# A change to a kernel

A Trainium2 kernel in Tile for eight cores. Each change is traced through the code before it is run; then its result is given, and at the end why.

## The kernel

This version passes the check below.

~~~python
import math
import ml_dtypes
import numpy as np
import concourse.bass as bass
import concourse.tile as tile
from concourse import mybir
from concourse.libnrt import (
    PhysicalAddress,
    get_dma_mask_from_physical,
    logical_to_physical_core_id,
)
BF = mybir.dt.bfloat16
F32 = mybir.dt.float32
U32 = mybir.dt.uint32
ALU = mybir.AluOpType
ACT = mybir.ActivationFunctionType
ET = mybir.EngineType
CORES = ("core_a", "core_b", "hbm")
NE = 12
KS = 3
ND = 32
def input_shard_spec():
    return {"L0_attn_hidden_states": (CORES, None, None)}
def _consts():
    bf = ml_dtypes.bfloat16
    p = np.arange(128)
    ident = np.eye(128, dtype=np.float32)
    cm = np.eye(256, dtype=np.float32) - 1.0 / 256.0
    cm = cm.reshape(2, 128, 256).transpose(1, 0, 2).reshape(128, 512)
    mask = np.where(p[None, :] > p[:, None], -1e30, 0.0).astype(np.float32)
    iota = np.tile(np.arange(NE, dtype=np.float32) / 64.0, (128, 2))
    mats = np.concatenate([ident, mask, cm, iota], axis=1).astype(bf)
    inv_freq = (np.float32(32.0) ** (-np.arange(0, 256, 2, dtype=np.float32) / np.float32(256))).astype(np.float32)
    ang = (np.arange(512, dtype=np.float32)[None, :] * inv_freq[:, None]).astype(np.float32)
    rope = np.concatenate([np.cos(ang), np.sin(ang)], axis=1).astype(bf)
    return mats, rope
def kernel(tc, ins, outs):
    nc = tc.nc
    out = outs[0]
    g = {k.replace("L0_attn_", "").replace("L0_ffn_", ""): v[(slice(None),) * len(v.shape)]
         for k, v in ins.items()}
    x = g["hidden_states"].flatten_outer_dims()
    mats_np, rope_np = _consts()
    mats_d = nc.inline_tensor(mats_np, name="mats")
    rope_d = nc.inline_tensor(rope_np, name="ropetab")
    with (
        tc.sbuf_pool(name="cst", bufs=1) as cst,
        tc.psum_pool(name="pmm", bufs=3) as pmm,
        tc.psum_pool(name="pacc", bufs=1) as pacc,
        tc.psum_pool(name="pwarm", bufs=1) as pwarm,
        tc.manual_schedule(),
    ):
        def sb(shape, dt, name):
            return cst.tile(shape, dt, name=name)
        def bank(name):
            return pmm.tile([128, 512], F32, name=name, tag="mm")
        def abank(k, name, shape=(128, 512), dt=F32):
            return pacc.tile(list(shape), dt, name=name, tag="a%d" % k)
        mm = nc.tensor.matmul
        xt = sb([128, 2, 512], BF, "xt")
        wqkt = sb([128, 2, 2, 256], BF, "wqkt")
        wt = [sb([128, 2, NE * 256], BF, "wt%d" % li) for li in range(2)]
        mats = sb([128, 792], BF, "mats_sb")
        rope = sb([128, 2, 512], BF, "rope_sb")
        wb = sb([128, 2, 17], BF, "wb")
        fc2n = sb([128, 2, 49], BF, "fc2n")
        u_sb = sb([36, 64], BF, "u_sb")
        pw = sb([64, 256], BF, "pw")
        b2 = sb([128, 256], BF, "b2sb")
        warm = sb([128, 512], BF, "warm")
        nc.vector.memset(warm[:], 0.0)
        nc.vector.memset(wb[:, 0], 0.0)
        nc.vector.memset(wb[:, 1], 1.0)
        nc.vector.memset(fc2n[:], 0.0)
        nc.vector.memset(b2[:], 0.0)
        nc.sync.dma_start_transpose(out=xt[:], in_=x[:, :])
        nc.sync.dma_start_transpose(out=wqkt[:, 0], in_=g["Wq"][:, :])
        nc.sync.dma_start_transpose(out=wqkt[:, 1], in_=g["Wk"][:, :])
        for li in range(2):
            w_flat = g["W%d" % (li + 1)].flatten_outer_dims()
            for r0 in range(0, NE * 256, 1536):
                nc.sync.dma_start_transpose(out=wt[li][:, :, r0:r0 + 1536], in_=w_flat[r0:r0 + 1536, :])
        with nc.allow_non_contiguous_dma(reason="tiny columns"):
            nc.scalar.dma_start(out=mats[:], in_=mats_d[:, :])
            for k in range(3):
                nc.scalar.dma_start(out=u_sb[k * 12:(k + 1) * 12, :], in_=g["U%d" % (k + 1)][:, :])
            nc.scalar.preload_act_table_set("natural_log_exp_and_others")
            nc.scalar.dma_start(out=rope[:], in_=rope_d[:, :].rearrange("p (a t) -> p a t", a=2))
            nc.gpsimd.dma_start(out=pw[:], in_=g["P_w"][:, :])
            nc.gpsimd.dma_start(out=fc2n[:, :, 0:16], in_=g["fc2_w"].rearrange("(c p) j -> p c j", p=128))
            nc.gpsimd.dma_start(
                out=fc2n[:, :, 16:17], in_=g["fc2_b"][:].rearrange("(c p o) -> p c o", p=128, o=1))
            nc.gpsimd.dma_start(out=wb[:, 0, 0:16], in_=g["fc1_w"].rearrange("j o -> o j").to_broadcast([128, 16]))
            nc.gpsimd.dma_start(out=wb[:, 1, 0:16], in_=g["fc1_b"][:].unsqueeze(0).to_broadcast([128, 16]))
            nc.gpsimd.dma_start(out=b2[24:36, :], in_=g["b2"][:, :])
        ident = mats[:, 0:128]
        maskn = mats[:, 128:256]
        cm = mats[:, 256:768].rearrange("p (c d) -> p c d", c=2)
        iota = mats[0:1, 768:792]
        ones1 = sb([128, 1], BF, "ones1")
        nc.vector.memset(ones1[:], 1.0)
        onesr = sb([128, 1], BF, "onesr")
        nc.vector.memset(onesr[:], 1.0)
        nc.vector.memset(onesr[0:ND, :], 0.0)
        ones256 = sb([128, 1], BF, "ones256")
        nc.vector.memset(ones256[:], 1.0 / 256.0)
        mhalf = sb([128, 4], F32, "mhalf")
        nc.vector.memset(mhalf[:], -0.5)
        lnc = sb([128, 3], F32, "lnc")
        nc.vector.memset(lnc[:, 0:1], 1e-5 * 2.0 ** -64)
        nc.vector.memset(lnc[:, 1:2], -32.0 * math.log(2.0))
        nc.vector.memset(lnc[:, 2:3], 32.0 * math.log(2.0))
        recv = [sb([128, 7, 256], BF, "recv%d" % i) for i in range(4)]
        wps = pwarm.tile([128, 512], F32, name="wps", tag="w")
        def busy(k, dst=None):
            dst = dst or wps
            for _ in range(k):
                mm(dst[:], lhsT=warm[:, 0:128], rhs=warm[:], start=True, stop=True)
        busy(9)
        pmean = sb([64, 1], F32, "pmean")
        pchi = sb([64, 256], BF, "pchi")
        pclo = sb([64, 256], BF, "pclo")
        nc.vector.reduce_sum(pmean[:], pw[:], axis=mybir.AxisListType.X)
        nc.vector.tensor_scalar_mul(pmean[:], pmean[:], 1.0 / 256.0)
        nc.vector.tensor_scalar(out=pchi[:], in0=pw[:], scalar1=pmean[:], scalar2=None, op0=ALU.subtract)
        nc.vector.scalar_tensor_tensor(out=pclo[:], in0=pw[:], scalar=pmean[:], in1=pchi[:],
                                       op0=ALU.subtract, op1=ALU.subtract)
        ut_ps = abank(0, "ut_ps", (128, 1024), BF)
        nc.tensor.transpose(ut_ps[0:64, 0:36], u_sb[:], mats[0:36, 0:36])
        ut = sb([64, 36], BF, "ut")
        nc.vector.tensor_copy(ut[:], ut_ps[0:64, 0:36])
        gps = abank(0, "g_ps")
        for c in range(2):
            for k, p_ in enumerate((pchi, pclo)):
                mm(gps[:, c * 36:(c + 1) * 36], lhsT=p_[:, c * 128:(c + 1) * 128], rhs=ut[:],
                   start=(c == 0 and k == 0), stop=(c == 1 and k == 1))
        ghi = sb([128, 2, 36], BF, "ghi")
        glo = sb([128, 2, 36], BF, "glo")
        gv = gps[:, 0:72].rearrange("p (c k) -> p c k", c=2)
        nc.vector.tensor_copy(ghi[:], gv)
        nc.vector.tensor_sub(glo[:], gv, ghi[:])
        nc.vector.tensor_copy(fc2n[:, :, 32:49], fc2n[:, :, 0:17])
        iotaf = sb([1, 24], F32, "iotaf")
        nc.vector.tensor_scalar_add(iotaf[:], iota, 512.0 - ND)
        GRP = ((0, 1), (1, 3))
        TS = [slice(i0 * 128, (i0 + T) * 128) for i0, T in GRP]
        NT = [T * 128 for _, T in GRP]
        rqk = sb([128, 2, 2, 512], BF, "rqk")
        o_sb = sb([128, 4], F32, "o_sb")
        qk = [sb([128, 2, 2, n], BF, "qk%d" % h) for h, n in enumerate(NT)]
        m1 = [sb([128, 4, n], BF, "m1%d" % h) for h, n in enumerate(NT)]
        m2 = [sb([128, 4, n], BF, "m2%d" % h) for h, n in enumerate(NT)]
        def qk_mm(h):
            n, ts = NT[h], TS[h]
            ps = None
            for oc in range(2):
                for a in range(2):
                    if h == 1:
                        ps = abank(3, "qk_ps") if oc + a == 0 else bank("qk_ps")
                    elif ps is None:
                        ps = abank(1, "qkA_ps")
                    k = 0 if h == 1 else oc * 2 + a
                    o = ps[:, k * n:(k + 1) * n]
                    for dc in range(2):
                        mm(o, lhsT=wqkt[:, a, dc, oc * 128:(oc + 1) * 128], rhs=xt[:, dc, ts],
                           start=(dc == 0), stop=(dc == 1))
                    if h == 1:
                        nc.scalar.copy(qk[h][:, oc, a], o)
            if h == 0:
                nc.scalar.copy(qk[h][:], ps[:].rearrange("p (b a t) -> p b a t", a=2, b=2))
        def rope_mul(h, b, k, eng):
            n, ts = NT[h], TS[h]
            s = slice(2 * b, 2 * b + 2)
            for m in ((m1, m2)[k],):
                eng.tensor_mul(m[h][:, s], qk[h][:, b], rope[:, k, ts].unsqueeze(1).to_broadcast([128, 2, n]))
        def rope_add(h):
            nc.vector.tensor_sub(rqk[:, 0, :, TS[h]], m1[h][:, 0:2], m2[h][:, 2:4])
            nc.vector.tensor_add(rqk[:, 1, :, TS[h]], m1[h][:, 2:4], m2[h][:, 0:2])
        def scores(i):
            ps = abank(3, "s_ps") if i == 3 else bank("s_ps")
            n = (i + 1) * 128
            for dh in range(2):
                mm(ps[:, 0:n], lhsT=rqk[:, dh, 0, i * 128:n], rhs=rqk[:, dh, 1, 0:n],
                   start=(dh == 0), stop=False)
            mm(ps[:, i * 128:n], lhsT=ident, rhs=maskn, start=False, stop=True)
            return ps
        def expsum(i, ps):
            n = (i + 1) * 128
            junk = cst.tile([128, 512], BF, name="junk", tag="junk", bufs=2)
            nc.scalar.activation(out=junk[:, 0:n], in_=ps[:, 0:n], func=ACT.Exp, scale=1.0 / 16.0,
                                 accum_out=o_sb[:, i:i + 1])
        qk_mm(0)
        qk_mm(1)
        V, P = nc.vector, nc.gpsimd
        for b in range(2):
            for k in range(2):
                rope_mul(0, b, k, V)
        rope_add(0)
        fps = abank(2, "f_ps")
        for c in range(2):
            mm(fps[0:49, 0:256], lhsT=fc2n[:, c, :], rhs=cm[:, c, :], start=(c == 0), stop=(c == 1))
        hps = abank(0, "h_ps")
        for c in range(2):
            for k, g_ in enumerate((ghi, glo)):
                mm(hps[0:49, 0:36], lhsT=fc2n[:, c, :], rhs=g_[:, c, :],
                   start=(c == 0 and k == 0), stop=(c == 1 and k == 1))
        s0 = scores(0)
        expsum(0, s0)
        busy(1)
        fhi = sb([49, 256], BF, "fhi")
        flo = sb([49, 256], BF, "flo")
        hhi = sb([49, 36], BF, "hhi")
        hlo = sb([49, 36], BF, "hlo")
        nc.scalar.copy(fhi[:], fps[0:49, 0:256])
        nc.vector.tensor_copy(hhi[:], hps[0:49, 0:36])
        nc.vector.tensor_sub(hlo[:], hps[0:49, 0:36], hhi[:])
        rope_mul(1, 0, 1, P)
        rope_mul(1, 0, 0, V)
        class R:
            pass
        rs_ = []
        uh = sb([128, 2, 512], BF, "uch")
        for h in range(2):
            r = R()
            T, n = GRP[h][1], NT[h]
            r.T, r.n, r.i0 = T, n, GRP[h][0]
            r.r32 = sb([128, T, 17], F32, "r32_%d" % h)
            r.rhl = sb([128, T, 49], BF, "rhl%d" % h)
            nc.gpsimd.memset(r.rhl[:], 0.0)
            r.rt = sb([49, n], BF, "rt%d" % h)
            r.sq = sb([128, 2, n], BF, "sq%d" % h)
            r.uh = uh[:, :, TS[h]]
            r.ve = sb([128, T], F32, "ve%d" % h)
            r.eps = sb([128, T], F32, "eps%d" % h)
            r.ln = sb([128, T], F32, "ln%d" % h)
            r.sc = sb([128, T, 3], F32, "sc%d" % h)
            r.rstd = r.sc[:, :, 0]
            G = 3 * T
            r.m8 = sb([128, G, 8], F32, "m8_%d" % h)
            r.dm = sb([128, G, 12], F32, "dm%d" % h)
            r.mk = sb([128, G, 12], BF, "mk%d" % h)
            r.ssum = sb([128, G], F32, "ssum%d" % h)
            r.cw = sb([128, T, 36], BF, "c_%d" % h)
            rs_.append(r)
        def z_x(h):
            r = rs_[h]
            r.zp = abank(1 + h, "z_ps%d" % h)
            for t in range(r.T):
                tk = slice((r.i0 + t) * 128, (r.i0 + t + 1) * 128)
                for c in range(2):
                    for k, g_ in enumerate((ghi, glo)):
                        mm(r.zp[:, t * 36:(t + 1) * 36], lhsT=xt[:, c, tk], rhs=g_[:, c, :],
                           start=(t == 0 and c == 0 and k == 0), stop=False)
        def uc_x(h):
            r = rs_[h]
            if h == 0:
                b = r.ucb = abank(0, "uc_ps0")
                r.uc = [b[:, 0:128], b[:, 128:256]]
            else:
                r.uc = [abank(k, "uc_ps%d" % (k + 1))[:, 0:r.n] for k in range(2)]
            for c in range(2):
                for dc in range(2):
                    mm(r.uc[c], lhsT=cm[:, dc, c * 128:(c + 1) * 128], rhs=xt[:, dc, TS[h]],
                       start=(dc == 0 and (h == 1 or c == 0)), stop=False)
        def hid(h, t):
            r = rs_[h]
            i = r.i0 + t
            nc.vector.scalar_tensor_tensor(out=r.r32[:, t], in0=wb[:, 0], scalar=o_sb[:, i:i + 1],
                                           in1=wb[:, 1], op0=ALU.mult, op1=ALU.add)
        def hid_hi(h):
            r = rs_[h]
            nc.vector.tensor_scalar_max(r.rhl[:, :, 0:17], r.r32[:], 0.0)
        def hid_lo(h):
            r = rs_[h]
            nc.vector.scalar_tensor_tensor(out=r.rhl[:, :, 32:49], in0=r.r32[:], scalar=0.0,
                                           in1=r.rhl[:, :, 0:17], op0=ALU.max, op1=ALU.subtract)
            r.tps = pmm.tile([128, 1024], BF, name="rt_ps", tag="mm")
            for t in range(r.T):
                nc.tensor.transpose(r.tps[0:49, t * 128:(t + 1) * 128], r.rhl[:, t], ident)
        def hid_copy(h):
            r = rs_[h]
            nc.scalar.copy(r.rt[:], r.tps[0:49, 0:r.n])
        def z_r(h):
            r = rs_[h]
            for k, h_ in enumerate((hhi, hlo)):
                for t in range(r.T):
                    mm(r.zp[:, t * 36:(t + 1) * 36], lhsT=r.rt[:, t * 128:(t + 1) * 128], rhs=h_[:],
                       start=False, stop=(k == 1 and t == r.T - 1))
        def uc_r(h):
            r = rs_[h]
            for c in range(2):
                cs = slice(c * 128, (c + 1) * 128)
                mm(r.uc[c], lhsT=fhi[:, cs], rhs=r.rt[:], start=False, stop=False)
                mm(r.uc[c], lhsT=flo[:, cs], rhs=r.rt[:], start=False, stop=(h == 1 or c == 1))
        def uc_copy(h):
            r = rs_[h]
            nc.scalar.copy(r.uh, r.ucb[:, 0:256].rearrange("p (c t) -> p c t", c=2))
            nc.scalar.activation(out=r.sq[:], in_=r.uh, func=ACT.Square)
        def uc_copy_act(h):
            r = rs_[h]
            for c in range(2):
                nc.scalar.copy(uh[:, c, TS[h]], r.uc[c])
        def square_dve(h):
            r = rs_[h]
            for c in range(2):
                nc.vector.tensor_mul(r.sq[:, c], uh[:, c, TS[h]], uh[:, c, TS[h]])
        def var(h):
            r = rs_[h]
            r.var = wps if h else abank(3, "var_ps")
            for t in range(r.T):
                for c in range(2):
                    mm(r.var[:, t:t + 1], lhsT=r.sq[:, c, t * 128:(t + 1) * 128], rhs=ones256[:],
                       start=(t == 0 and c == 0), stop=(t == r.T - 1 and c == 1))
        def rstd(h):
            r = rs_[h]
            if h == 1:
                nc.scalar.activation(out=r.ln[:], in_=r.var[:, 0:r.T], func=ACT.Ln, bias=lnc[:, 0:1],
                                     scale=2.0 ** -64)
                nc.scalar.activation(out=r.rstd, in_=r.ln[:], func=ACT.Exp, scale=-0.5, bias=lnc[:, 1:2])
                nc.scalar.activation(out=r.sc[:, :, 1:3], in_=r.ln[:].unsqueeze(2).to_broadcast([128, r.T, 2]),
                                     func=ACT.Exp, scale=0.5, bias=lnc[:, 2:3])
                return
            nc.vector.tensor_scalar_add(r.ve[:], r.var[:, 0:r.T], 1e-5)
            nc.gpsimd.tensor_tensor(out=r.rstd, in0=r.ve[:], in1=mhalf[:, 0:r.T], op=ALU.pow)
        def top3(h):
            r = rs_[h]
            G = 3 * r.T
            zv = r.zp[:, 0:36 * r.T].rearrange("p (s e) -> p s e", s=G)
            for s in range(G):
                nc.vector.max(out=r.m8[:, s, :], in_=r.zp[:, s * 12:(s + 1) * 12])
            nc.vector.tensor_tensor(out=r.mk[:], in0=zv, in1=r.m8[:, :, 2:3].to_broadcast([128, G, 12]),
                                    op=ALU.is_lt)
            nc.vector.tensor_sub(r.dm[:], zv, r.m8[:, :, 0:1].to_broadcast([128, G, 12]))
        def mask(h):
            r = rs_[h]
            nc.vector.scalar_tensor_tensor(out=r.dm[:], in0=r.mk[:], scalar=-1e30, in1=r.dm[:],
                                           op0=ALU.mult, op1=ALU.add)
        def scale_exp(h):
            r = rs_[h]
            if h == 0:
                nc.scalar.activation(out=r.dm[:], in_=r.dm[:], func=ACT.Exp, scale=r.sc[:, 0, 0:1])
                return
            dmt = r.dm[:].rearrange("p (t s) e -> p t (s e)", t=r.T)
            nc.vector.tensor_mul(dmt, dmt, r.rstd.unsqueeze(2).to_broadcast([128, r.T, 36]))
            nc.scalar.activation(out=r.dm[:], in_=r.dm[:], func=ACT.Exp)
        def std(h):
            r = rs_[h]
            nc.vector.tensor_mul(r.sc[:, :, 1:3], r.ve[:].unsqueeze(2).to_broadcast([128, r.T, 2]),
                                 r.sc[:, :, 0:1].to_broadcast([128, r.T, 2]))
            nc.vector.tensor_scalar_mul(r.eps[:], r.ve[:], 1e-5)
        def weights_steps(h):
            r = rs_[h]
            T = r.T
            sv = r.ssum[:].rearrange("p (t s) -> p t s", t=T)
            return [
                lambda: nc.vector.reduce_sum(r.ssum[:], r.dm[:], axis=mybir.AxisListType.X),
                lambda: nc.vector.reciprocal(r.ssum[:], r.ssum[:]),
                lambda: nc.vector.tensor_mul(sv, sv, r.sc[:]),
                lambda: nc.vector.tensor_mul(
                    r.cw[:].rearrange("p t (s e) -> p t s e", s=3),
                    r.dm[:].rearrange("p (t s) e -> p t s e", t=T),
                    sv.unsqueeze(3).to_broadcast([128, T, 3, 12])),
            ]
        key = sb([1, 24], F32, "key")
        k8 = sb([1, 2, 8], F32, "k8")
        pk = sb([1, 24], U32, "pk")
        def count():
            cps = bank("cnt_ps")
            for t in range(4):
                r, k = (rs_[1], 3 * (t - 1)) if t else (rs_[0], 0)
                mm(cps[0:1, 0:24], lhsT=(ones1 if t else onesr)[:],
                   rhs=r.mk[:, k:k + 2, :].rearrange("p s e -> p (s e)"), start=(t == 0), stop=(t == 3))
            return cps
        def rank_steps(cps):
            def idx_(k):
                return lambda: nc.vector.max_index(out=pk[:, k * KS:k * KS + 8], in_max=k8[:, k, :],
                                                   in_values=key[:, k * 12:(k + 1) * 12])
            def top_(k):
                return lambda: nc.vector.max(out=k8[:, k, :], in_=key[:, k * 12:(k + 1) * 12])
            return [
                lambda: nc.vector.tensor_sub(key[:], iotaf[:], cps[0:1, 0:24]),
                top_(0), top_(1), idx_(0), idx_(1),
                lambda: nc.vector.tensor_tensor(out=pk[:, 2 * KS:2 * KS + 1], in0=k8[:, 0, KS:KS + 1],
                                                in1=k8[:, 1, KS:KS + 1], op=ALU.max),
            ]
        why = "indices of the 12-wide maxima are below 12, and a count is at most 512 tokens"
        def load(n0, n1, engines, top):
            return nc.values_load_multi_w_load_instructions(
                pk[0:1, n0:n1], engines=engines, min_val=0, max_val=top,
                skip_runtime_bounds_check_because=why)[1]
        def cw_bcast(t, col):
            c = rs_[1].cw[:, t - 1, col] if t else rs_[0].cw[:, 0, col]
            return c.to_broadcast([128, 128])
        diag = [sb([ND, NE, ND], BF, "diag%d" % k) for k in range(2)]
        yTs = sb([128, 2, 512], BF, "yTs")
        nc.gpsimd.memset(yTs[:, :, ND:128], 0.0)
        onesD = sb([ND, 128], BF, "onesD")
        nc.gpsimd.memset(onesD[:], 1.0)
        def diagD():
            sh = [ND, NE, ND]
            for k, eng in enumerate((nc.vector, nc.gpsimd)):
                eng.tensor_mul(diag[k][:], rs_[0].cw[0:ND, 0, k * NE:(k + 1) * NE].unsqueeze(2).to_broadcast(sh),
                               mats[0:ND, 0:ND].unsqueeze(1).to_broadcast(sh))
        def cbD(k, dst, copy):
            ps = bank("cbD_ps")
            mm(ps[:, 0:NE * ND], lhsT=onesD[:], rhs=diag[k][:].rearrange("p e t -> p (e t)"),
               start=True, stop=True)
            copy(dst[:], ps[:, 0:NE * ND].rearrange("p (e t) -> p e t", e=NE))
        def one(c):
            return slice(c, c + 1)
        cT = sb([128, 512], BF, "cT")
        nc.gpsimd.memset(cT[:], 0.0)
        def scaled(dst, src, cb, eng=None):
            sh = list(dst.shape)
            (eng or nc.vector).tensor_mul(dst, src.unsqueeze(1).to_broadcast(sh), cb.unsqueeze(2).to_broadcast(sh))
        def ffn1(acc, t, xe, ks, experts, first, last):
            for k, e in zip(ks, experts):
                for hc in range(2):
                    for dc in range(2):
                        w0 = e * 256 + hc * 128
                        lhs = wt[0][:, dc, w0:w0 + 128] if isinstance(e, int) else wt[0][:, dc, bass.ds(w0, 128)]
                        mm(acc[:, hc, t], lhsT=lhs, rhs=xe(k, dc),
                           start=(k == first and dc == 0 and hc == 0), stop=(k == last and dc == 1 and hc == 1))
        def residual(t, first=True):
            for c in range(2):
                mm(y[t][:, c * 128:(c + 1) * 128], lhsT=uh[:, c, t * 128:(t + 1) * 128], rhs=ident,
                   start=(first and c == 0), stop=False)
        def bias(t):
            mm(y[t], lhsT=cT[:, t * 128:(t + 1) * 128], rhs=b2[:], start=False, stop=False)
        def ffn2(t, ii):
            for k, e in enumerate(ii):
                for hc in range(2):
                    mm(y[t], lhsT=he[:, k, hc, t * 128:(t + 1) * 128], rhs=wt[1][:, hc, bass.ds(e * 256, 256)],
                       start=False, stop=(k == KS - 1 and hc == 1))
        lns = {}
        yns = []
        for i in range(4):
            lns[i] = (sb([128, 6], F32, "st%d" % i), sb([128, 2], F32, "mv%d" % i), sb([128, 2], F32, "rs%d" % i))
            yns.append(sb([128, 256], BF, "yn%d" % i))
        def eps_(i):
            return rs_[1].eps[:, i - 1:i] if i else rs_[0].eps[:]
        def ln2_stats(i, y):
            st, mv, rs = lns[i]
            nc.vector.bn_stats(out=st[:], in_=y)
            nc.vector.bn_aggr(out=mv[:], in_=st[:])
        def ln2_pow(i):
            _, mv, rs = lns[i]
            nc.gpsimd.tensor_add(rs[:, 1:2], mv[:, 1:2], eps_(i))
            nc.gpsimd.tensor_tensor(out=rs[:, 0:1], in0=rs[:, 1:2], in1=mhalf[:, 0:1], op=ALU.pow)
        def ln2_sqrt(i):
            _, mv, rs = lns[i]
            nc.scalar.activation(out=rs[:, 0:1], in_=mv[:, 1:2], func=ACT.Sqrt, bias=eps_(i))
        def ln2_scale(i):
            _, mv, rs = lns[i]
            nc.vector.tensor_scalar(out=rs[:, 1:2], in0=mv[:, 0:1], scalar1=rs[:, 0:1], scalar2=-1.0,
                                    op0=ALU.mult, op1=ALU.mult)
        def ln2_out(i, y):
            rs = lns[i][2]
            nc.scalar.activation(out=yns[i][:], in_=y, func=ACT.Identity, scale=rs[:, 0:1], bias=rs[:, 1:2])
        def ln2_apply(i, y):
            _, mv, rs = lns[i]
            if i:
                nc.vector.reciprocal(rs[:, 0:1], rs[:, 0:1])
            nc.vector.tensor_scalar(out=yns[i][:], in0=y, scalar1=mv[:, 0:1], scalar2=rs[:, 0:1],
                                    op0=ALU.subtract, op1=ALU.mult)
        def exchange(yns):
            for arm in tc.SwitchCoreId([ET.Pool, ET.SP]):
                rank_ = arm.logical % 8
                base = arm.logical - rank_
                for i, yn in enumerate(yns):
                    rows = slice(i * 128, (i + 1) * 128)
                    if rank_ == 0:
                        nc.gpsimd.dma_start(out=out[0, rows, :], in_=yn[:])
                        cc.wait_entry_barrier(synchronizes=[recv[i][:]])
                        total = 0
                        for r in range(1, 8):
                            sp = logical_to_physical_core_id(base + r, arm.node_id_4)
                            total += get_dma_mask_from_physical(sp, arm.pa.phys).bit_count()
                        cc.wait_inc(cc.sems[i], total, acquire=[recv[i][:]])
                        nc.sync.dma_start(out=out[1:8, rows, :].rearrange("r p d -> p r d"), in_=recv[i][:])
                    else:
                        tp = logical_to_physical_core_id(base, arm.node_id_4)
                        pa = PhysicalAddress.from_phys(tp, node_id=arm.node_id_4)
                        cc.remote_dma(
                            recv[i][:, rank_ - 1, :], yn[:], remote_sem=cc.sems[i],
                            pid=pa.pnc, routing_id=pa.rid,
                            dma_engine_mask=get_dma_mask_from_physical(arm.pa.phys, tp))
        cbD1 = sb([128, NE, ND], BF, "cbD1")
        cbD2 = sb([128, NE, ND], BF, "cbD2")
        xeD = sb([128, NE, 2, ND], BF, "xeD")
        heD = sb([128, NE, 2, ND], BF, "heD")
        hTD = sb([128, 2, ND], BF, "hTD")
        cb1 = sb([128, KS + NE, 512], BF, "cb1")
        cb2 = sb([128, KS + NE, 512], BF, "cb2")
        xe = sb([128, KS + NE, 2, 512], BF, "xe")
        he = sb([128, KS + NE, 2, 512], BF, "he")
        hT = sb([128, 2, 512], BF, "hT")
        nc.gpsimd.memset(he[:, :, :, 0:ND], 0.0)
        z_x(0)
        uc_x(0)
        busy(3)
        hid(0, 0)
        rope_mul(1, 1, 0, V)
        hid_hi(0)
        hid_lo(0)
        hid_copy(0)
        rope_mul(1, 1, 1, V)
        nc.vector.tensor_sub(flo[:], fps[0:49, 0:256], fhi[:])
        z_x(1)
        z_r(0)
        uc_r(0)
        uc_copy(0)
        busy(2)
        rope_add(1)
        top3(0)
        mask(0)
        sps = [scores(1)]
        var(0)
        rstd(0)
        sps += [scores(2), scores(3)]
        expsum(1, sps[0])
        expsum(2, sps[1])
        scale_exp(0)
        expsum(3, sps[2])
        hid(1, 0)
        hid(1, 1)
        std(0)
        ws = weights_steps(0)
        for f in ws[:-1]:
            f()
        hid(1, 2)
        ws[-1]()
        uc_x(1)
        busy(1)
        hid_hi(1)
        hid_lo(1)
        diagD()
        hid_copy(1)
        cbD(0, cbD1, V.tensor_copy)
        cbD(1, cbD2, nc.scalar.copy)
        scaled(xeD[:], uh[:, :, 0:ND], cbD1[:], nc.gpsimd)
        accD = abank(2, "accD")[:, 0:2 * ND].rearrange("p (c t) -> p c t", c=2)
        def ffn1D(es):
            ffn1(accD, slice(0, ND), lambda k, dc: xeD[:, k, dc], es, es, 0, NE - 1)
        z_r(1)
        uc_r(1)
        r = rs_[1]
        for c in range(2):
            nc.scalar.activation(out=r.sq[:, c], in_=r.uc[c], func=ACT.Square)
        nc.scalar.copy(uh[:, 0, TS[1]], r.uc[0])
        busy(1)
        top3(1)
        var(1)
        cps = count()
        rstd(1)
        ffn1D(range(NE))
        rk = rank_steps(cps)
        mask(1)
        nc.vector.tensor_copy(uh[:, 1, TS[1]], r.uc[1])
        rk[0]()
        nc.vector.tensor_scalar(out=r.eps[:], in0=r.var[:, 0:r.T], scalar1=1e-5, scalar2=1e-5,
                                op0=ALU.add, op1=ALU.mult)
        scale_exp(1)
        for f in rk[1:-1]:
            f()
        y = [pwarm.tile([128, 512], F32, name="y0", tag="w")[:, 0:256], abank(3, "y1")[:, 0:256]]
        accs = [abank(1, "acc0"), None]
        nc.scalar.preload_act_table_set("gelu_and_others")
        coll = tc.collective(replica_groups=[list(range(8))], shared_outs=[r_[:] for r_ in recv], sems=4)
        with coll as cc:
            idx = load(0, 2 * KS, [ET.PE], NE - 1)
            idx, idx2 = idx[:KS], idx[KS:]
            SEG = [slice(ND, 256), slice(256, 512)]
            def tk(t):
                return slice(t * 128, (t + 1) * 128)
            def tx(t):
                return slice(ND, 128) if t == 0 else tk(t)
            def av(h):
                n = SEG[h].stop - SEG[h].start
                return accs[h][:, 0:2 * n].rearrange("p (c t) -> p c t", c=2)
            def gelu(h):
                nc.scalar.activation(out=hT[:, :, SEG[h]], in_=av(h), func=ACT.Gelu)
            def f1(h, k0, k1):
                t = SEG[h]
                ffn1(av(h), slice(0, t.stop - t.start), lambda k, dc: xe[:, k, dc, t], range(k0, k1), idx[k0:k1],
                     0, KS - 1)
            def cb_mm(ii, t, name):
                ps = bank(name)
                for k, i in enumerate(ii):
                    mm(ps[:, tk(k)], lhsT=cw_bcast(t, bass.ds(i, 1)), rhs=ident, start=True, stop=True)
                return ps
            def cb_copy(dst, t, ps):
                nc.scalar.copy(dst[:, 0:KS, tk(t)], ps[:, 0:KS * 128].rearrange("p (k t) -> p k t", k=KS))
            def xes(t, k0, k1):
                scaled(xe[:, k0:k1, :, t], uh[:, :, t], cb1[:, k0:k1, t])
            def hes(t, k0, k1, eng=None):
                scaled(he[:, k0:k1, :, t], hT[:, :, t], cb2[:, k0:k1, t], eng)
            def y_all(t, last):
                for c in range(2):
                    mm(y[t][:, tk(c)], lhsT=yTs[:, c, tk(t)], rhs=ident, start=False, stop=(last and c == 1))
            def first_stats():
                nc.vector.bn_stats(out=lns[0][0][:], in_=y[0])
                nc.vector.bn_aggr(out=lns[0][1][:], in_=lns[0][0][:])
            idx2w = [i + 12 for i in idx2]
            residual(0)
            residual(1)
            ps = [cb_mm(idx, 0, "cb1_ps")]
            ws = weights_steps(1)
            ws[0]()
            rk[-1]()
            for f in ws[1:]:
                f()
            ps += [cb_mm(idx, t, "cb1_ps") for t in range(1, 3)]
            more = load(2 * KS, 2 * KS + 1, [ET.PE, ET.Activation, ET.DVE], 1)[0]
            nc.scalar.activation(out=hTD[:], in_=accD, func=ACT.Gelu)
            scaled(heD[:], hTD[:], cbD2[:])
            cb_copy(cb1, 0, ps[0])
            xes(tx(0), 0, KS)
            cb_copy(cb1, 1, ps[1])
            xes(tx(1), 0, KS)
            cb_copy(cb1, 2, ps[2])
            xes(tx(2), 0, KS)
            yTp = abank(0, "yTp")
            for e in range(NE):
                for oc in range(2):
                    for hc in range(2):
                        w0 = e * 256 + oc * 128
                        mm(yTp[:, oc * ND:(oc + 1) * ND], lhsT=wt[1][:, hc, w0:w0 + 128], rhs=heD[:, e, hc],
                           start=(e == 0 and oc == 0 and hc == 0), stop=(e == NE - 1 and oc == 1 and hc == 1))
            cb_copy(cb1, 3, cb_mm(idx, 3, "cb1_ps"))
            cb_copy(cb2, 0, cb_mm(idx2w, 0, "cb2_ps"))
            f1(0, 0, KS)
            nc.vector.tensor_copy(yTs[:, :, 0:ND], yTp[:, 0:2 * ND].rearrange("p (c t) -> p c t", c=2))
            xes(tx(3), 0, KS)
            ctp = pmm.tile([128, 1024], BF, name="cT_ps", tag="mm")
            for t in range(4):
                nc.tensor.transpose(ctp[0:36, tk(t)], (rs_[1].cw[:, t - 1] if t else rs_[0].cw[:, 0]), ident)
            ps = [cb_mm(idx2w, t, "cb2_ps") for t in range(1, 3)]
            gelu(0)
            hes(tx(0), 0, KS)
            nc.scalar.copy(cT[0:36, :], ctp[0:36, 0:512])
            for t, p_ in enumerate(ps):
                cb_copy(cb2, t + 1, p_)
            hes(tx(1), 0, KS)
            accs[1] = abank(2, "acc1")
            f1(1, 0, KS)
            p_ = cb_mm(idx2w, 3, "cb2_ps")
            nc.vector.tensor_copy(cb2[:, 0:KS, tk(3)], p_[:, 0:KS * 128].rearrange("p (k t) -> p k t", k=KS))
            gelu(1)
            hes(tx(2), 0, KS)
            y_all(0, False)
            bias(0)
            ffn2(0, idx2)
            y.append(abank(1, "y2")[:, 0:256])
            y.append(abank(0, "y3")[:, 0:256])
            with tc.If(more < 1) as cmp:
                bias(1)
                ffn2(1, idx2)
                residual(2)
                nc.scalar.copy(lns[0][2][:, 1:2], mhalf[:, 0:1])
                first_stats()
            with cmp.Else():
                for e in range(NE):
                    for b_, dst in ((0, cb1), (12, cb2)):
                        ps = bank("cb_ps")
                        mm(ps[:], lhsT=mats[0:36, one(b_ + e)].to_broadcast([36, 128]), rhs=cT[0:36, :], start=True, stop=True)
                        nc.scalar.copy(dst[:, KS + e, :], ps[:])
                    xes(slice(0, 512), KS + e, KS + e + 1)
                hps_ = [bank("hs_ps"), accs[1]]
                for e in range(NE):
                    for hc in range(2):
                        for dc in range(2):
                            w0 = e * 256 + hc * 128
                            mm(hps_[hc][:], lhsT=wt[0][:, dc, w0:w0 + 128], rhs=xe[:, KS + e, dc, :],
                               start=(e == 0 and dc == 0), stop=(e == NE - 1 and dc == 1))
                for hc in range(2):
                    nc.scalar.activation(out=hT[:, hc, :], in_=hps_[hc][:], func=ACT.Gelu)
                for e in range(NE):
                    hes(slice(ND, 512), KS + e, KS + e + 1)
                nc.vector.memset(he[:, 0:KS, :, 256:384], 0.0)
                nc.vector.memset(cb2[:, 0:KS, 384:512], 0.0)
                ysp = [bank("ys_ps") for _ in range(2)]
                for e in range(NE):
                    for oc in range(2):
                        for hc in range(2):
                            w0 = e * 256 + oc * 128
                            mm(ysp[oc][:], lhsT=wt[1][:, hc, w0:w0 + 128], rhs=he[:, KS + e, hc, :],
                               start=(e == 0 and hc == 0), stop=(e == NE - 1 and hc == 1))
                for oc in range(2):
                    nc.scalar.copy(yTs[:, oc, ND:512], ysp[oc][:, ND:512])
                for t in range(2):
                    residual(t)
                    bias(t)
                    y_all(t, True)
                nc.vector.tensor_add(uh[:, :, 256:512], uh[:, :, 256:512], yTs[:, :, 256:512])
                residual(2)
                first_stats()
            def recip(i):
                nc.vector.reciprocal(lns[i][2][:, 0:1], lns[i][2][:, 0:1])
            def stats(i):
                nc.vector.bn_stats(out=lns[i][0][:], in_=y[i])
            def aggr(i):
                nc.vector.bn_aggr(out=lns[i][1][:], in_=lns[i][0][:])
            def apply_(i):
                nc.vector.tensor_scalar(out=yns[i][:], in0=y[i], scalar1=lns[i][1][:, 0:1],
                                        scalar2=lns[i][2][:, 0:1], op0=ALU.subtract, op1=ALU.mult)
            nc.scalar.preload_act_table_set("sqrt_and_others")
            bias(2)
            ffn2(2, idx2)
            hes(tx(3), 0, 1)
            for k in range(1, KS):
                hes(tx(3), k, k + 1, nc.gpsimd)
            ln2_sqrt(0)
            stats(1)
            recip(0)
            aggr(1)
            apply_(0)
            ln2_sqrt(1)
            residual(3)
            bias(3)
            ffn2(3, idx2)
            recip(1)
            ln2_scale(1)
            ln2_out(1, y[1])
            stats(2)
            aggr(2)
            ln2_sqrt(2)
            stats(3)
            recip(2)
            aggr(3)
            ln2_scale(2)
            ln2_sqrt(3)
            ln2_out(2, y[2])
            recip(3)
            apply_(3)
            exchange(yns)
~~~

## The check

Each version is built for the chip and then run in the instruction-level simulator with its race detector on. The run must end, and the outputs must be finite and agree with the reference within bounds. A version can fail by a data race, a semaphore race, a deadlock, NaN or inf, wrong values, a read of memory that it has not written, or a refusal by the build. The simulator fills memory that was never written with NaN and refuses most reads of bytes that still belong to an earlier tile. Tile gives a tile its slot at its first write; tiles of one tag take their slots in the order in which the code first writes them, while other ready work may be reordered; a deadlock over slots is found when the kernel is built.

## Change 1, to the kernel above

~~~diff
--- before.py
+++ after.py
@@ -644,20 +644,18 @@
             hes(tx(1), 0, KS)
             accs[1] = abank(2, "acc1")
             f1(1, 0, KS)
-            p_ = cb_mm(idx2w, 3, "cb2_ps")
-            nc.vector.tensor_copy(cb2[:, 0:KS, tk(3)], p_[:, 0:KS * 128].rearrange("p (k t) -> p k t", k=KS))
-            gelu(1)
-            hes(tx(2), 0, KS)
             y_all(0, False)
             bias(0)
             ffn2(0, idx2)
+            ps = cb_mm(idx2w, 3, "cb2_ps")
             y.append(abank(1, "y2")[:, 0:256])
             y.append(abank(0, "y3")[:, 0:256])
             with tc.If(more < 1) as cmp:
                 bias(1)
                 ffn2(1, idx2)
                 residual(2)
-                nc.scalar.copy(lns[0][2][:, 1:2], mhalf[:, 0:1])
+                gelu(1)
+                hes(tx(2), 0, KS)
                 first_stats()
             with cmp.Else():
                 for e in range(NE):
@@ -678,7 +676,7 @@
                 for e in range(NE):
                     hes(slice(ND, 512), KS + e, KS + e + 1)
                 nc.vector.memset(he[:, 0:KS, :, 256:384], 0.0)
-                nc.vector.memset(cb2[:, 0:KS, 384:512], 0.0)
+                nc.vector.memset(hT[:, :, 384:512], 0.0)
                 ysp = [bank("ys_ps") for _ in range(2)]
                 for e in range(NE):
                     for oc in range(2):
@@ -707,15 +705,15 @@
             nc.scalar.preload_act_table_set("sqrt_and_others")
             bias(2)
             ffn2(2, idx2)
-            hes(tx(3), 0, 1)
-            for k in range(1, KS):
-                hes(tx(3), k, k + 1, nc.gpsimd)
             ln2_sqrt(0)
+            cb_copy(cb2, 3, ps)
             stats(1)
             recip(0)
             aggr(1)
             apply_(0)
             ln2_sqrt(1)
+            for k in range(KS):
+                hes(tx(3), k, k + 1)
             residual(3)
             bias(3)
             ffn2(3, idx2)
~~~

### Trace

1. The hunks, in order.
 - Hunk 1 removes the PSUM tile `p_`, its VectorE copy into `cb2[:, 0:KS, tk(3)]`, `gelu(1)` and `hes(tx(2), 0, KS)`. After `ffn2(0, idx2)` it adds `ps = cb_mm(idx2w, 3, "cb2_ps")` (tag "mm", 3 bufs). In the If arm it drops the small ACT copy into `lns[0][2][:, 1:2]` and adds `gelu(1)` and `hes(tx(2), 0, KS)`.
 - Hunk 2, in the Else arm, replaces the memset of `cb2[:, 0:KS, 384:512]` by one of `hT[:, :, 384:512]`.
 - Hunk 3 moves `hes(tx(3), ...)` below `ln2_sqrt(1)`, all on VectorE, and adds `cb_copy(cb2, 3, ps)` after `ln2_sqrt(0)`.

2. `gelu(1)` in the If arm. It reads `av(1)` from `accs[1]` (bank a2), written by `f1(1, 0, KS)` before the If, and writes `hT[:, :, 256:512]`. Does the Else arm need it? There `hps_ = [bank("hs_ps"), accs[1]]` reopens acc1 with `start=(e == 0 and dc == 0)`, and both `hT[:, hc, :]` halves are written over all 512 columns. So `hT` 256:512 is defined on either path.

3. `hes(tx(2), 0, KS)` in the If arm writes `he[:, 0:3, :, 256:384]`, read later by `ffn2(2, idx2)`. It needs `cb2[:, 0:3, 256:384]`, copied before the If by the loop over t = 1, 2. In the Else arm the same `he` bytes are zeroed by `nc.vector.memset(he[:, 0:KS, :, 256:384], 0.0)`. Both arms leave token block 2 defined.

4. The changed memset. In the Else arm, `hes(slice(ND, 512), KS + e, KS + e + 1)` reads `hT` for e = 0..11 and precedes the memset in the code; Tile tracks the write after read. The later `hes(tx(3), k, k + 1)` multiplies zero `hT` by `cb2`, giving zero for any finite `cb2`. The arithmetic intent holds for block 3.

5. The removed ACT copy wrote column 1 of `rs` for i = 0. Readers of that column are `ln2_scale` and `ln2_out`, called here for 1 and 2 only; `apply_(0)` reads `lns[0][2][:, 0:1]`, produced by `ln2_sqrt(0)` and `recip(0)`. Nothing loses a producer.

6. Which tile does `ps` name at `cb_copy(cb2, 3, ps)`? Before the If it is the cb2_ps tile of block 3. Inside `cb_mm`, `ps` is local to that function. The Else body, however, is in the kernel's own scope and holds `ps = bank("cb_ps")` inside `for e in range(NE)` and `for b_, dst in ((0, cb1), (12, cb2))`. A `with` block opens no Python scope, and both arms are traced at build time whatever the run takes. First trip: e = 0, b_ = 0 rebinds `ps`. Middle trip: e = 6, b_ = 0, the 13th cb_ps. Last trip: e = 11, b_ = 12, the 24th cb_ps. After the Else, `ps` is that 24th tile. In the old code the name was `p_`, read before the If, so this rebinding did no harm.

7. Consequence for the instruction. `cb_copy` emits `nc.scalar.copy(dst[:, 0:KS, tk(t)], ps[:, 0:KS * 128]...)`, so ScalarE reads 384 columns of the 24th cb_ps. The only write of that tile is the matmul `mm(ps[:], lhsT=mats[0:36, one(b_ + e)]..., start=True, stop=True)`, in the Else arm. The block 3 cb2_ps tile is now written and never read.

8. Run with `more < 1`. The Else matmuls do not execute, so the 24th cb_ps is never written. `cb_copy`, outside both arms, executes all the same. Its slot holds whatever an earlier mm tile left. Could it be the right bytes by luck? If slots rotate, number the block 3 cb2_ps slot as X; the 24th following tile falls on X + 24, and 24 mod 3 = 0, so it is the same slot. The values could then be right, yet those bytes still belong to the cb2_ps tile while the read is through the cb_ps tile. The check states that such a read is refused.

9. Run with the Else arm instead. The 24th cb_ps is written; columns 0:384 of it are finite; `hT[:, :, 384:512]` is zero, so block 3 of `he` is zero. Values would be right there. Which arm does the input take? `more` is the larger fourth-best key, (480 − unselected count) + e/64, over the two gates. It is below 1 when, past the first 32 tokens, only three experts are used in each gate. The inputs are not printed; the sparse arm is the one the surrounding code is built to favour.

10. Slots at build time. The 24th cb_ps now has an accessor after the Else, so it cannot be released inside it. After it the Else first writes hs_ps, then two ys_ps: three more mm tiles on 3 bufs. Does this close a cycle? With strict rotation hs_ps takes X+1, ys_ps 0 takes X+2 and ys_ps 1 takes X again, which waits for a copy placed after the block holding its own writer: a deadlock. With any free slot acceptable, hs_ps is finished after its Gelu, before the ys_ps matmuls, and ys_ps 1 can have that slot. Allocation is from a free pool, so the second reading is the better supported; the deadlock stays possible.

11. Step 8's coincidence rests on rotation, which step 10 does not settle. With a free pool the slot of the 24th cb_ps may be any of three, so the stale bytes may instead be another token block's weights. Either way the reader's tile was not written on that path.

12. Remaining places. `hes(tx(3), k, k + 1)` for k = 0, 1, 2 on VectorE reads `cb2` block 3 after the ScalarE copy, tracked by Tile, and comes before `ffn2(3, idx2)`. ScalarE may read fp32 PSUM and write bf16 SBUF. The copy comes after the sqrt set is loaded; the Trainium skill's ScalarE page lists copy among the functions present in every set. No further fault there.

13. Weighing. The rebound `ps` is certain on every schedule; its first effect on the sparse path is a read of a tile that this run never wrote, over bytes of an earlier tile. The build deadlock over the mm slots is the rival, since it would be met earlier, but needs strict rotation. A pass would need the dense path or a tolerant ownership check. The forecast is a refused read of unwritten or foreign bytes.

Verdict before the run: it reads memory that it has not written, or goes out of bounds (chance of passing: 9 in 100).

### Result

The version failed with a data race.

~~~text
concourse.bass_interp.WorkerRaceCondition: Worker process crashed during simulation: 1 (exit code 1), 2 (exit code 1), 3 (exit code 1), 4 (exit code 1), 5 (exit code 1), 6 (exit code 1), 7 (exit code 1), 8 (exit code 1)
Worker 1 raised bass_rust.PsumBankConflict: PSUM bank conflict (core 0): Activation READ(cb_ps_800) and the earlier PE WRITE(cb2_ps_700) both use PSUM bank 2, partitions 0-31, and nothing orders them: the earlier instruction is PE instruction #550 and engine Activation is only synchronized with PE instructions through #544. Two engines may not access one 2048-byte PSUM bank within the same 32-partition quadrant at the same time, reads included and whether or not their bytes overlap (here partitions 0-127 on PE and 0-127 on Activation): the bank is one single-ported RAM per partition and the ha [cut]
Prior Instruction I-703 :  PE Matmult out=[dt.float32@cb2_ps_700_set+256:[[512, 128], [1, 128]]] in=[dt.bfloat16@mats_sb_112_set:[[792, 128], [1, 128]], dt.bfloat16@c_1_286_set:R[PE_tmp_10227][[108, 128], [0, 128]]] start_tensor_calc=True stop_tensor_calc=True tile_size=(128, 128) tile_position=(0, 0) ldweights=False  update:S[PE_88]+=3 layer=timed_kernel
Current Instruction I-945 : ACT TensorCopy out=[dt.bfloat16@cb2_320_set+384:[[7680, 128], [512, 3], [1, 128]]] in=[dt.float32@cb_ps_800_set:[[512, 128], [1, 384]]]  update:S[Activation_88]++1 layer=timed_kernel
Prior Instruction Traceback:
File "kernel.py", line 650, in kernel
ps = cb_mm(idx2w, 3, "cb2_ps")
File "kernel.py", line 590, in cb_mm
mm(ps[:, tk(k)], lhsT=cw_bcast(t, bass
~~~

## Trying a fix

Steps 6 to 8 found it: the Else arm rebinds `ps`, so ACT I-945 reads `cb_ps_800` in bank 2, where PE #550 (I-703) wrote `cb2_ps_700`. Activation is synchronized only through #544; the message is cut. The block 3 tile needs a name that the arm leaves alone.

~~~diff
--- before.py
+++ after.py
@@ -648,5 +648,5 @@
             bias(0)
             ffn2(0, idx2)
-            ps = cb_mm(idx2w, 3, "cb2_ps")
+            p_ = cb_mm(idx2w, 3, "cb2_ps")
             y.append(abank(1, "y2")[:, 0:256])
             y.append(abank(0, "y3")[:, 0:256])
@@ -707,5 +707,5 @@
             ffn2(2, idx2)
             ln2_sqrt(0)
-            cb_copy(cb2, 3, ps)
+            cb_copy(cb2, 3, p_)
             stats(1)
             recip(0)
~~~

Neither arm binds `p_`, so the copy reads the tile written by I-703 and Tile orders it after that matmul. The new risk is that this tile holds one of three mm slots across the Else, leaving two for `cb_ps`, `hs_ps` and both `ys_ps`. `hs_ps` is free after its Gelu, before the second `ys_ps` needs a slot. The failing version was built with its last `cb_ps` held in a similar way, so a deadlock is unlikely. Chance of passing: 87 in 100.

The patched version deadlocked.

~~~text
concourse.bass_interp.DeadlockException: Deadlock detected!
Tile cb_ps_720 (needed by I-706, BassTileConditionalBlock from kernel.py::653) is waiting for a slot of tag 'mm' of pool 'pmm' (bufs=3); only 1 of that tag's slots is held (by cb2_ps_700), but this control-flow block can't start until as many are free as its body uses.
If the tiles on a line above must be live at the same time, raise bufs= for their tag or give some of them another tag.
Core 0, ins I-936, InstLoadActFuncSet from kernel.py::705 deadlocked waiting for instruction I-706, BassTileConditionalBlock from kernel.py::653 to start in instruction I-936
Core 0, ins I-937, InstMatmult from kernel.py::429 deadlocked waiting for instruction I-932, InstMatmult from kernel.py::426 to start in instruction I-937
[cut]
~~~

### A second try, on top of the first

The rebinding is gone, but the first patch fell short: a deadlock that the wrong name had hidden now shows. Before the If, `p_` writes `cb2_ps_700` in tag 'mm', and its only reader, `cb_copy(cb2, 3, p_)`, stands after the arms. I-706 starts only when as many mm slots are free as its body uses. One of three is held, so the body, likely through `cb_ps`, `hs_ps` and two `ys_ps`, needs all three. The copy waits behind the block, and the block waits for the copy's release. The message is cut. The tile needs a bank that no arm takes. Tag a0 serves: `yTp` is read before the If, and `y3` is first written by `residual(3)`, after the copy. The matmul then stays before the If.

~~~diff
--- before.py
+++ after.py
@@ -585,6 +585,6 @@
                 ffn1(av(h), slice(0, t.stop - t.start), lambda k, dc: xe[:, k, dc, t], range(k0, k1), idx[k0:k1],
                      0, KS - 1)
-            def cb_mm(ii, t, name):
-                ps = bank(name)
+            def cb_mm(ii, t, name, ps=None):
+                ps = bank(name) if ps is None else ps
                 for k, i in enumerate(ii):
                     mm(ps[:, tk(k)], lhsT=cw_bcast(t, bass.ds(i, 1)), rhs=ident, start=True, stop=True)
@@ -648,5 +648,5 @@
             bias(0)
             ffn2(0, idx2)
-            p_ = cb_mm(idx2w, 3, "cb2_ps")
+            p_ = cb_mm(idx2w, 3, "cb2_ps", abank(0, "cb2_ps3"))
             y.append(abank(1, "y2")[:, 0:256])
             y.append(abank(0, "y3")[:, 0:256])
~~~

All three mm slots can be freed before the block, and neither arm writes a tile of tag a0. Its order of first writes becomes `yTp`, `cb2_ps3`, `y3`, each after the last read of the one before, and no bank is added. The new risk is `residual(3)` waiting for the ScalarE copy; that copy needs nothing from `y3`, so no cycle forms. A fault beyond the copy could still show. Chance of passing: 91 in 100.

The patched version passed the check.

The run confirms that the copy now waits for its own matmuls and that tag a0 clears the deadlock; the patched version was not run on a chip. This cures the fault and keeps the matmul before the If. It gives up a0 until the copy is done, so `y3` waits. The first try's "so a deadlock is unlikely" is false: the failing version's last `cb_ps` took its slot inside the block, while `cb2_ps` held one before it. Calling `cb_mm` after the arms is another place to mend.

## Why change 1 failed

A read's wait follows the tile that it names: here ScalarE's copy was ordered behind the Else arm's matmul, which the If path does not run. Before the change the VectorE copy of `p_` stood ahead of the If and named the tile just written. The rule comes from the message; the Trainium skill's PSUM page says the same two engines on one bank and quadrant at once raise an error and colliding reads return wrong data. A chip would be exposed if the two overlap (not run).

The second rule comes from the first try's run: a control-flow block starts only when as many slots of a tag are free as its body uses for tiles that it first writes, whichever arm runs. A tile written before the block, used in neither arm and read after it, with that order kept as here by `tc.manual_schedule()`, therefore needs a tag with a slot to spare.

The trace in hindsight. Step 6 found the cause exactly. Steps 8 and 13 then drew the wrong failure. Step 8 saw that on the If path the copy reads through a tile whose writer never ran, and that the slot could be that of cb2_ps; it ended with a refused read.

It assumed the ownership check is met first and did not ask what orders ScalarE after the last writer of those bytes. Having seen that both could fall on one slot, and so on one bank, the trace had the unordered pair in hand. Step 13's "tolerant ownership check" would not have let the version pass either, since the missing order remains.

Step 10's rival did not occur in the failing version, which was built and simulated. Its question was the right one to ask of a repair, but its two readings, rotation or any free slot, both looked at slots taken one by one. The first try's run shows that the block also asks for its slots before it starts. In the failing version the cb2_ps tile had no reader after the arms and so held nothing across them; with its reader restored it did, and the block could not start. The patched version holds no "mm" slot there.

Step 11's doubt about the slot is settled for that build: both tiles used bank 2. Step 5 has a slip without effect: `ln2_scale` writes column 1 of `rs` and does not read it; only `ln2_out` reads it here, so the removed ACT copy still leaves no reader without a producer.

To carry over. When a change carries a Python name across a Tile If/Else, check whether either arm rebinds it, since both are traced; then ask which writer the later read is ordered behind on the path that runs, before asking whose bytes it finds. When the tile itself is carried across, count its slot against all that the arms use of its tag.
